# A change to a kernel

A Trainium2 kernel in raw Bass. Each change is traced through the code before it is run; then its result is given, and at the end why.

## The inputs

From the reference program:

~~~python
kernel_name = 'mk_seq_postln_d1_jaxref_r8_8ce2a7'
~~~

The reference program's inputs, by name, type and shape:

~~~text
L0_attn_x: float32 [8, 256, 256]
L0_attn_Wq1: float32 [256, 256]
L0_attn_Wq2: float32 [256, 256]
L0_attn_Wk: float32 [256, 256]
L0_attn_Wv: float32 [256, 256]
L0_attn_Wlam: float32 [256, 16]
L0_attn_Wo: float32 [256, 256]
L0_ffn_router_weight: float32 [8, 256]
L0_ffn_sh_gate: float32 [1024, 256]
L0_ffn_sh_up: float32 [1024, 256]
L0_ffn_sh_down: float32 [256, 1024]
L0_ffn_r_gate: float32 [128, 256]
L0_ffn_r_up: float32 [128, 256]
L0_ffn_r_down: float32 [256, 128]
~~~

## The kernel

This version passes the check below. Parts that the changes do not touch are left out, as marked.

~~~python
from contextlib import ExitStack
import concourse.bass as bass
from concourse import mybir
P = 128
B, T, D = 8, 256, 256
HEADS = 16
HEAD_DIM = D // HEADS
QHEADS = 2 * HEADS
INTER, MOE_INTER, ROUTED = 1024, 128, 8
TT = T // P
DK = D // P
FF_UNITS = (INTER + MOE_INTER) // P
SHARED_UNITS = INTER // P
QK_BLOCKS = 3 * D // P
Q_BLOCKS = 2 * D // P
QK_JOBS = QK_BLOCKS // 2
BLOCK_HEADS = P // HEAD_DIM
PROJ_COLS = 4 * D + HEADS
Q_PARTS = (0, 0, 0, 1, 1, 2)
K_PARTS = (0, 1, 2, 0, 1, 0)
SLOTS = len(Q_PARTS)
K_RUNS = ((5, 1), (3, 2), (0, 3))
STACK_LOADS = SLOTS + len(K_RUNS)
STACK_ROWS = SLOTS * HEAD_DIM
MAX_PARTS = 2
GROUPS = 8
# ... lines 27 to 49 stand in the diff
W_ROUTER = W_OUT + 1
SCALE = float(HEAD_DIM) ** -0.5
NEG = -3.0e38
EPS = 1e-5
RSQRT_SEED = float(0x5F3759DF - 0x400000)
F32 = mybir.dt.float32
F32R = mybir.dt.float32r
BF16 = mybir.dt.bfloat16
I32 = mybir.dt.int32
# ... lines 59 to 61 left out
def build_layer(nc, x, xT, w_proj, w_out, w_gu, w_down, w_router, out):
    with ExitStack() as ctx:
        def sb(name, shape, dt=F32):
            return ctx.enter_context(nc.sbuf_tensor(name, shape, dt))
        def sem(name):
            return ctx.enter_context(nc.semaphore(name))
# ... lines 68 to 76 left out
        xt_raw = sb("xt_raw", [P, DK, T])
        xt_hi, xt_lo = sb("xt_hi", [P, DK, T], F32R), sb("xt_lo", [P, DK, T], F32R)
        parts = sb("parts", [P, 3, QK_BLOCKS, T], BF16)
        rest = sb("rest", [P, QK_JOBS, 2 * T])
# ... lines 81 to 88 left out
        yv = sb("yv", [P, GROUPS, T])
        recip = sb("recip", [P, 3, HEADS])
        y1 = sb("y1", [P, TT, D])
        y2 = sb("y2", [P, TT, D])
        yT_hi, yT_lo = sb("yT_hi", [P, DK, T], F32R), sb("yT_lo", [P, DK, T], F32R)
        x_in = sb("x_in", [P, TT, D])
        z1 = sb("z1", [P, TT, D])
        x1 = sb("x1", [P, TT, D])
        x1T_hi, x1T_lo = sb("x1T_hi", [P, DK, T], F32R), sb("x1T_lo", [P, DK, T], F32R)
# ... lines 98 to 103 stand in the diff
        h_hi, h_lo = sb("h_hi", [P, FF_UNITS, T], F32R), sb("h_lo", [P, FF_UNITS, T], F32R)
        logitT = sb("logitT", [ROUTED, T])
        top8 = sb("top8", [P, TT, 8])
        comb = sb("comb", [P, 6, TT])
        z2 = sb("z2", [P, TT, D])
        out_t = sb("out_t", [P, TT, D])
        prob_flat = prob[:, :, :, :].rearrange("p a b c -> p (a b c)")
        wp_raw = prob_flat[:, 0:DK * PROJ_COLS].rearrange("p (k n) -> p k n", k=DK)
        wo_raw, wr_raw = z1[:, :, :], z2[:, :, 0:P]
        gu_cols = 2 * FF_UNITS * P
        yv_cols = GROUPS * T
        GU_PIECES = ((1, slice(0, gu_cols), prob_flat[:, DK * PROJ_COLS:DK * PROJ_COLS + gu_cols]),
                     (0, slice(0, yv_cols), yv[:, :, :].rearrange("p g t -> p (g t)")),
                     (0, slice(yv_cols, gu_cols), out_t[:, 0, 0:gu_cols - yv_cols]))
# ... lines 118 to 121 left out
        def proj_chunk(c):
            return slice(c * 2 * P, (c + 1) * 2 * P if c < QK_JOBS else PROJ_COLS)
        ring = [ctx.enter_context(nc.psum_tensor(f"ring{k}", [P, 512], F32)) for k in range(RING)]
        ybank = [ctx.enter_context(nc.psum_tensor(f"ybank{k}", [P, 512], F32)) for k in range(2)]
        misc = ctx.enter_context(nc.psum_tensor("misc", [P, 512], F32))
# ... lines 127 to 138 left out
        xt_hi_done, xt_lo_done = sem("xt_hi_done"), sem("xt_lo_done")
        qk_full, qk_h_done, qk_rest_done, qk_m_done, qk_l_done = (sem(n) for n in ("qk_full", "qk_h_done", "qk_rest_done", "qk_m_done", "qk_l_done"))
        v_full, v_copied, v_done = sem("v_full"), sem("v_copied"), sem("v_done")
        s_full, max_done = sem("s_full"), sem("max_done")
        maxT_full, max_h_done, max_l_done = sem("maxT_full"), sem("max_h_done"), sem("max_l_done")
        t_full, exp_done, causal_done, pv_full, yv_done = (sem(n) for n in ("t_full", "exp_done", "causal_done", "pv_full", "yv_done"))
        y1_full, y2_full, y1_done, y2_done, y_done = (sem(n) for n in ("y1_full", "y2_full", "y1_done", "y2_done", "y_done"))
        yT_full, yT_hi_done, yT_lo_done, wo_full, z1_done = (sem(n) for n in ("yT_full", "yT_hi_done", "yT_lo_done", "wo_full", "z1_done"))
        x1_done, x1T_full, x1T_hi_done, x1T_lo_done, residual_done = (sem(n) for n in ("x1_done", "x1T_full", "x1T_hi_done", "x1T_lo_done", "residual_done"))
        attn_step = sem("attn_step")
        gu_full, gate_th_done, gate_done, h_done, h_hi_done, h_lo_done = (sem(n) for n in ("gu_full", "gate_th_done", "gate_done", "h_done", "h_hi_done", "h_lo_done"))
# ... lines 150 to 160 stand in the diff
        @block.sync
        def _(sp):
            def load_xt(b):
                if not is_first(b):
                    sp.wait_ge(xt_hi_done, b)
                    sp.wait_ge(xt_lo_done, b)
                    own_wait(sp)
                sp.dma_start(xt_raw[:, :, :], xT[b].rearrange("(k p) t -> p k t", p=P)).then_inc(xt_loaded, 16)
            def store_part(b, n, p):
                sp.wait_ge((qk_h_done, qk_m_done, qk_l_done)[p], b * QK_JOBS + n + 1)
# ... lines 171 to 176 left out
            def load_stacks(b, p):
                sp.wait_ge(parts_stored[p], (b + 1) * (16 * QK_JOBS))
# ... lines 179 to 185 left out
            def load_max(b):
                for p, made in enumerate((max_h_done, max_l_done)):
                    sp.wait_ge(made, b + 1)
                    sp.dma_start(q_stack[STACK_ROWS + p:STACK_ROWS + p + 1, :, :, :], max_parts[:, p, :]).then_inc(max_loaded, 16)
            def load_x(b):
                if not is_first(b):
# ... lines 192 to 194 left out
            def store_out(b):
                sp.wait_ge(out_done, (b + 1) * TT)
                own_wait(sp)
                sp.dma_start(out[b].rearrange("(t p) d -> p t d", p=P), out_t[:, :, :]).then_inc(out_stored, 16)
            def iteration(i, has_next=True, has_last=True):
                if has_next and not is_first(i):
                    load_xt(i + 1)
                load_x(i)
                if has_next:
                    store_parts(i + 1, range(QK_JOBS - 1))
                load_max(i)
                if has_next:
                    store_parts(i + 1, range(QK_JOBS - 1, QK_JOBS))
                if is_first(i):
                    for n, (units, raw) in enumerate(DOWN_PIECES):
                        sp.dma_start(raw, w_down.rearrange("(n p) d -> p n d", p=P)[:, units, :]).then_inc(wd_loaded[n], 16)
                if has_last:
                    store_out(i - 2)
                if has_next:
# ... lines 214 to 232 left out
            iteration(0, has_last=False)
            iteration(1, has_last=False)
            with sp.Fori(2, B - 1) as i:
                iteration(i)
            iteration(B - 1, has_next=False)
# ... lines 238 to 241 left out
        def _(pool):
            pool.memset(z2[:, :, :], 0.0).then_inc(consts_made, 1)
# ... lines 244 to 247 left out
            pool.memset(ident_b[:, :], 0.0).then_inc(const_step, 1)
            pool.memset(mask_b[:, :], 0.0).then_inc(const_step, 1)
            pool.memset(v_ones[:, :, :, HEAD_DIM:V_COLS], 0.0).then_inc(const_step, 1)
            pool.wait_ge(const_step, 5)
            for m in (ident, ident_b):
                pool.affine_select(out=m[:, :], in_=m[:, :], compare_op=ALU.not_equal, fill=1.0, base=0,
                                   pattern=[[-1, P]], channel_multiplier=1).then_inc(consts_made, 1)
# ... lines 255 to 260 stand in the diff
                for n in jobs:
                    pool.wait_ge(qk_m_done, b * QK_JOBS + n + 1)
                    view = "p (b t) -> p b t"
                    pool.tensor_tensor(parts[:, 2, 2 * n:2 * n + 2, :], rest[:, n, :].rearrange(view, b=2),
                                       parts[:, 1, 2 * n:2 * n + 2, :], ALU.subtract).then_inc(qk_l_done, 1)
            def split_weight(n, lo, raw, hi):
                pool.wait_ge(mlp_w_hi_done, n)
                pool.tensor_tensor(lo, raw, hi.bitcast(F32), ALU.subtract).then_inc(mlp_w_lo_done, 1)
            def h_rests(b, units):
                for n in units:
                    pool.wait_ge(h_hi_done, b * FF_UNITS + n + 1)
                    pool.tensor_tensor(h_lo[:, n, :], h_full[:, n % RING, :], h_hi[:, n, :].bitcast(F32),
                                       ALU.subtract).then_inc(h_lo_done, 1)
            def causal(b, groups):
                for g in groups:
                    first = prob[:, g % RING, 0:2, :].rearrange("p x (h q) -> p (x h) q", h=2)[:, :, 0:P]
                    last = prob[:, g % RING, 2, :].rearrange("p (h q) -> p h q", q=P)
                    for units, v in ((2, first), (3, last)):
                        pool.wait_ge(exp_done, b * T_UNITS + 3 * g + units)
                        own_wait(pool)
# ... lines 281 to 286 stand in the diff
                if has_next:
                    third_parts(i + 1, range(QK_JOBS - 1))
# ... lines 289 to 300 stand in the diff
                    for n, (units, raw) in enumerate(DOWN_PIECES):
                        split_weight(W_GATE_UP + n + 1, wd_lo[:, units, :], raw, wd_hi[:, units, :])
            third_parts(0)
            iteration(0, True, False)
            iteration(1, True, True)
            with pool.Fori(2, B - 1) as i:
                iteration(i, True, True)
            iteration(B - 1, False, True)
            h_rests(B - 1, range(FF_UNITS))
        @block.scalar
        def _(act):
            def copy(o, i):
                return nc.scalar.activation(o, i, ACT.Copy)
            def split_xt(b):
                act.wait_ge(xt_loaded, (b + 1) * 16)
                copy(xt_hi[:, :, :], xt_raw[:, :, :]).then_inc(xt_hi_done, 1)
            def first_part(b, n):
                act.wait_ge(qk_full, b * QK_JOBS + n + 1)
                copy(parts[:, 0, 2 * n:2 * n + 2, :], qk_bank(b, n)[:, :].rearrange("p (b t) -> p b t", b=2)).then_inc(qk_h_done, 1)
            def second_part(b, n):
                act.wait_ge(qk_rest_done, b * QK_JOBS + n + 1)
                copy(parts[:, 1, 2 * n:2 * n + 2, :], rest[:, n, :].rearrange("p (b t) -> p b t", b=2)).then_inc(qk_m_done, 1)
            def values(b, t):
                act.wait_ge(v_full, b * TT + t + 1)
                copy(v_ones[:, t, :, 0:HEAD_DIM], ring[1 + t][:, 0:D].rearrange("p (h d) -> p h d", h=HEADS)).then_inc(v_copied, 1)
                act.activation(lam_th[:, t, :], ring[1 + t][:, D:D + HEADS], ACT.Tanh, scale=0.5).then_inc(v_done, 1)
            def max_first(b):
                act.wait_ge(maxT_full, b + 1)
                if not is_first(b):
                    act.wait_ge(max_loaded, b * (16 * MAX_PARTS))
                copy(max_parts[:, 0, :], misc[0:QHEADS, 0:T]).then_inc(max_h_done, 1)
            def exps(b, g, units=range(3)):
                for u in units:
                    act.wait_ge(t_full, b * T_UNITS + 3 * g + u + 1)
                    if u == 0 and g >= RING:
                        act.wait_ge(pv_full, b * GROUPS + g - RING + 1)
                    act.activation(prob[:, g % RING, u, :], ring[u][:, :], ACT.Exp, scale=SCALE).then_inc(exp_done, 1)
            def gate_tanh(b, n):
                act.wait_ge(gu_full, b * FF_UNITS + n + 1)
                if is_first(b) and n == 0:
# ... lines 341 to 343 left out
                act.activation(gate_t[:, n % RING, :], ff[n % 2][:, 0:T], ACT.Tanh, scale=0.5).then_inc(gate_th_done, 1)
# ... lines 345 to 353 left out
                    if n > 0:
                        h_first(b, n - 1)
            def yT_first(b):
                act.wait_ge(yT_full, b + 1)
                copy(yT_hi[:, :, :], misc[:, :].rearrange("p (k t) -> p k t", k=DK)).then_inc(yT_hi_done, 1)
            def residual(b):
                act.wait_ge(x1_done, (b + 1) * TT)
# ... lines 361 to 366 stand in the diff
            def router(b, bank=ff[0]):
                act.wait_ge(logitT_full, b + 1)
                copy(logitT[:, :], bank[0:ROUTED, 0:T]).then_inc(logitT_done, 1)
            def router_exp(b):
                act.wait_ge(router_step, b * ROUTER_STEPS + 1)
                act.activation(comb[:, 1, :], comb[:, 0, :], ACT.Exp).then_inc(top_exp_done, 1)
            def iteration(i, has_next=True, has_prev=True):
                if has_next:
                    split_xt(i + 1)
                    for p in range(2):
                        act.wait_ge(parts_stored[p], (i + 1) * (16 * QK_JOBS))
                for u in range(S_UNITS):
                    if is_first(i) and u == QK_AT[0] + 3:
                        for n, (k, cols, raw) in enumerate(GU_PIECES):
                            split_weight(wg_hi[:, k, cols], raw, wg_loaded[n], mlp_w_hi_done)
# ... lines 382 to 390 stand in the diff
                            router(i - 1)
                        if u == LOGIT_AT + 1:
                            router_exp(i - 1)
                if has_prev and TANH_FIRST:
                    mlp_units(i - 1, FF_LAST_MAX)
                max_first(i)
                if has_prev:
# ... lines 398 to 405 stand in the diff
                if has_prev:
                    h_first(i - 1, FF_MAX[-1])
                exps(i, 1)
# ... lines 409 to 414 stand in the diff
                        split_weight(wd_hi[:, units, :], raw, wd_loaded[n], mlp_w_hi_done)
                if has_prev:
                    residual(i - 1)
                    mlp_units(i - 1, FF_Y0)
                    mlp_units(i - 1, FF_Y1)
                if has_next:
                    values(i + 1, 0)
                yT_first(i)
                if has_prev:
                    mlp_units(i - 1, FF_YT)
                if has_next:
                    values(i + 1, 1)
                if has_prev:
# ... lines 428 to 431 left out
            split_xt(0)
            for c in range(QK_JOBS):
                split_weight(wp_hi[:, :, proj_chunk(c)], wp_raw[:, :, proj_chunk(c)], wp_loaded[c])
                if c > 0:
                    first_part(0, c - 1)
            split_weight(wp_hi[:, :, proj_chunk(QK_JOBS)], wp_raw[:, :, proj_chunk(QK_JOBS)], wp_loaded[QK_JOBS])
            second_part(0, 0)
            first_part(0, QK_JOBS - 1)
            for n in range(1, QK_JOBS):
                second_part(0, n)
            act.wait_ge(consts_made, CONSTS)
            for t in range(TT):
                values(0, t)
            split_weight(wo_hi[:, :, :], wo_raw, wo_loaded)
            split_weight(wr_hi[:, :, :], wr_raw, wr_loaded)
            iteration(0, has_prev=False)
            iteration(1)
# ... lines 449 to 454 stand in the diff
            router_exp(B - 1)
            mlp_units(B - 1, range(1, FF_UNITS))
            residual(B - 1)
            h_first(B - 1, FF_UNITS - 1)
        @block.tensor
        def _(pe):
            def product(o, lhs_hi, lhs_lo, rhs_hi, rhs_lo, first, last):
                pe.matmul(o, lhs_lo, rhs_hi, start=first, stop=False)
                pe.matmul(o, lhs_hi, rhs_lo, start=False, stop=False)
                return pe.matmul(o, lhs_hi, rhs_hi, start=False, stop=last)
            def qk_job(b, n):
                if n == 0:
                    pe.wait_ge(xt_hi_done, b + 1)
                    pe.wait_ge(xt_lo_done, b + 1)
                if is_first(b):
# ... lines 470 to 476 stand in the diff
                    else:
                        pe.wait_ge(z1_done, b - 1)
                for h in range(2):
                    f = slice((2 * n + h) * P, (2 * n + h + 1) * P)
                    for k in range(DK):
                        mm = product(qk_bank(b, n)[:, h * T:(h + 1) * T], wp_hi[:, k, f], wp_lo[:, k, f],
                                     xt_hi[:, k, :], xt_lo[:, k, :], k == 0, k == DK - 1)
                mm.then_inc(qk_full, 1)
            def v_job(b, t):
                q = slice(t * P, (t + 1) * P)
                w = slice(3 * D, PROJ_COLS)
                for k in range(DK):
                    mm = product(ring[1 + t][:, 0:D + HEADS], xt_hi[:, k, q], xt_lo[:, k, q], wp_hi[:, k, w], wp_lo[:, k, w],
# ... lines 490 to 498 left out
            def s_unit(b, u):
                if u == 0:
                    if not is_first(b):
                        pe.wait_ge(exp_done, b * T_UNITS - RING + 1)
                elif u < RING:
# ... lines 504 to 519 left out
            def max_job(b, has_prev):
                pe.wait_ge(max_done, b * S_UNITS + S_UNITS)
                if has_prev:
                    pe.wait_ge(x1T_lo_done, b)
                for t in range(TT):
                    mm = pe.transpose(misc[0:QHEADS, t * P:(t + 1) * P], neg_max[:, t, :], ident[:, :])
# ... lines 526 to 538 left out
                        for j in range(2):
                            n = 2 * g + j
                            mm = pe.matmul(ring[u][:, j * T:(j + 1) * T].rearrange("p (h q) -> p h q", h=2), k_head(rows, n, slice(P, T)),
                                           q_pair(rows, n, slice(P, T)), start=True, stop=True)
                    mm.then_inc(t_full, 1)
            def pv_group(b, g, has_next):
                bank = ybank[g % 2]
# ... lines 546 to 552 stand in the diff
                    pe.wait_ge(y2_done, b * TT)
                for t in range(TT):
                    pe.wait_ge(causal_done, b * (2 * GROUPS) + 2 * g + t + 1)
                    for j in range(4):
                        if t == 0:
                            p = prob[:, g % RING, j // 2, (j % 2) * T:(j % 2 + 1) * T]
                        else:
# ... lines 560 to 562 left out
                mm.then_inc(pv_full, 1)
            def y_jobs(b, t):
                for k, (done, full) in enumerate(((y1_done, y1_full), (y2_done, y2_full))):
                    if t == 0:
                        pe.wait_ge(yv_done, b * GROUPS + (k + 1) * (GROUPS // 2))
                        pe.wait_ge(yv_done, b * GROUPS + GROUPS - 1 + k)
                    else:
                        pe.wait_ge(done, b * TT + t)
# ... lines 571 to 578 stand in the diff
                        mm = pe.transpose(misc[:, k * T + t * P:k * T + (t + 1) * P], y1[:, t, k * P:(k + 1) * P], ident[:, :])
                mm.then_inc(yT_full, 1)
            def wo_job(b):
                pe.wait_ge(yT_hi_done, b + 1)
                pe.wait_ge(yT_lo_done, b + 1)
                pe.wait_ge(y1_done, (b + 1) * TT)
                if is_first(b):
                    pe.wait_ge(w_hi_done, W_OUT)
                    pe.wait_ge(w_lo_done, W_OUT)
                for t in range(TT):
                    q = slice(t * P, (t + 1) * P)
                    for k in range(DK):
                        mm = product(ybank[0][:, t * D:(t + 1) * D], yT_hi[:, k, q], yT_lo[:, k, q], wo_hi[:, k, :], wo_lo[:, k, :],
                                     k == 0, k == DK - 1)
                mm.then_inc(wo_full, 1)
            def x1T_job(b):
                pe.wait_ge(yT_lo_done, b + 1)
                for t in range(TT):
                    pe.wait_ge(x1_done, b * TT + t + 1)
                    for k in range(DK):
                        mm = pe.transpose(misc[:, k * T + t * P:k * T + (t + 1) * P], x1[:, t, k * P:(k + 1) * P], ident[:, :])
                mm.then_inc(x1T_full, 1)
            def gu_units(b, units, router_first=True):
                for n in units:
# ... lines 603 to 615 left out
                    if is_first(b) and n == 0:
# ... lines 617 to 623 left out
            def router_job(b, bank=ff[0]):
                pe.wait_ge(x1T_hi_done, b + 1)
                pe.wait_ge(x1T_lo_done, b + 1)
                if not is_first(b):
# ... lines 628 to 634 left out
            def logit_job(b, bank=ff[1]):
                if not is_first(b):
# ... lines 637 to 642 left out
            def down(bank, t, units, first, last):
                for n in units:
                    q = slice(t * P, (t + 1) * P)
                    mm = product(bank[:, t * D:(t + 1) * D], h_hi[:, n, q], h_lo[:, n, q], wd_hi[:, n, :], wd_lo[:, n, :],
                                 n == first, n == last)
                return mm
            def shared_chunk(b, c, bank=ff[1]):
# ... lines 650 to 653 left out
                elif bank is not ff[1]:
# ... lines 655 to 666 left out
            def iteration(i, has_next=True, has_prev=True, has_last=True):
                pe.wait_ge(stack_loaded, (i + 1) * (16 * STACK_LOADS))
                for u in range(S_UNITS):
                    s_unit(i, u)
                    if has_next and u in QK_AT:
                        qk_job(i + 1, QK_AT.index(u))
                    if has_last and u in SHARED_AT:
                        shared_chunk(i - 2, SHARED_AT.index(u))
                    if has_prev and u == X1T_AT:
                        x1T_job(i - 1)
                    if has_prev and u == ROUTER_AT:
                        router_job(i - 1)
                    if has_last and u == ROUTED_AT:
                        routed_job(i - 2)
                    if has_prev and u == LOGIT_AT:
                        logit_job(i - 1)
                if has_prev:
                    gu_units(i - 1, FF_LAST_MAX)
                max_job(i, has_prev)
                if has_prev:
                    gu_units(i - 1, FF_MAX)
                pe.wait_ge(max_loaded, (i + 1) * (16 * MAX_PARTS))
                for g in range(GROUPS + 2):
                    if g < GROUPS:
# ... lines 691 to 696 stand in the diff
                if has_prev:
                    gu_units(i - 1, FF_Y0)
                y_jobs(i, 1)
                if has_prev:
# ... lines 701 to 707 stand in the diff
                    v_job(i + 1, 1)
                wo_job(i)
            for n in range(QK_JOBS):
                qk_job(0, n)
            pe.wait_ge(w_hi_done, W_PROJ)
            pe.wait_ge(w_lo_done, W_PROJ)
            for t in range(TT):
                v_job(0, t)
            pe.wait_ge(consts_made, CONSTS)
            iteration(0, has_prev=False, has_last=False)
            iteration(1, has_last=False)
# ... lines 719 to 721 left out
            iteration(B - 1, has_next=False)
# ... lines 723 to 727 left out
            router_job(B - 1, ybank[1])
            gu_units(B - 1, range(0, 1), router_first=False)
            logit_job(B - 1, ybank[0])
# ... lines 731 to 735 left out
        def _(dve):
            def stepper(semaphore, done):
                count = [done]
                def step(ins):
                    count[0] = count[0] + 1
                    ins.then_inc(semaphore, 1)
                def settle():
# ... lines 743 to 762 stand in the diff
                for t in range(TT):
# ... lines 764 to 774 stand in the diff
            def qk_rest(b, n):
                dve.wait_ge(qk_h_done, b * QK_JOBS + n + 1)
                dve.tensor_tensor(rest[:, n, :].rearrange("p (b t) -> p b t", b=2), qk_bank(b, n)[:, :].rearrange("p (b t) -> p b t", b=2),
                                  parts[:, 0, 2 * n:2 * n + 2, :], ALU.subtract).then_inc(qk_rest_done, 1)
            def row_max(b, u):
                dve.wait_ge(s_full, b * S_UNITS + u + 1)
                if u < QHEADS // 4:
# ... lines 782 to 787 left out
            def max_second(b):
                dve.wait_ge(max_h_done, b + 1)
                dve.tensor_tensor(max_parts[:, 1, :], misc[0:QHEADS, 0:T], max_parts[:, 0, :], ALU.subtract).then_inc(max_l_done, 1)
            def mlp_unit(b, n):
                dve.wait_ge(gate_th_done, b * FF_UNITS + n + 1)
                dve.scalar_tensor_tensor(gate_t[:, n % RING, :], gate_t[:, n % RING, :], 1.0, ff[n % 2][:, 0:T], ALU.add,
                                         ALU.mult).then_inc(gate_done, 1)
# ... lines 795 to 797 left out
                dve.scalar_tensor_tensor(h_full[:, n % RING, :], gate_t[:, n % RING, :], 0.5, ff[n % 2][:, T:2 * T], ALU.mult,
                                         ALU.mult).then_inc(h_done, 1)
            def evacuate_pv(b, g):
                dve.wait_ge(pv_full, b * GROUPS + g + 1)
                dve.tensor_copy(yv[:, g, :], ybank[g % 2][:, 0:T]).then_inc(yv_done, 1)
            def normalize_y(b, t, step, settle):
# ... lines 804 to 808 left out
                step(dve.reciprocal(recip[:, 0, :], heads(ybank[0])[:, :, HEAD_DIM]))
                dve.wait_ge(y2_full, b * TT + t + 1)
                step(dve.reciprocal(recip[:, 1, :], heads(ybank[1])[:, :, HEAD_DIM]))
                settle()
                step(dve.tensor_tensor(recip[:, 2, :], recip[:, 1, :], lam[:, t, :], ALU.mult))
                view = "p (h d) -> p h d"
                dve.tensor_tensor(y1[:, t, :].rearrange(view, h=HEADS), heads(ybank[0])[:, :, 0:HEAD_DIM], wide(recip[:, 0, :]),
                                  ALU.mult).then_inc(y1_done, 1)
                settle()
                dve.tensor_tensor(y2[:, t, :].rearrange(view, h=HEADS), heads(ybank[1])[:, :, 0:HEAD_DIM], wide(recip[:, 2, :]),
                                  ALU.mult).then_inc(y2_done, 1)
                dve.wait_ge(y1_done, b * TT + t + 1)
                dve.wait_ge(y2_done, b * TT + t + 1)
                dve.tensor_tensor(y1[:, t, :], y1[:, t, :], y2[:, t, :], ALU.subtract).then_inc(y_done, 1)
            def yT_second(b):
                dve.wait_ge(yT_hi_done, b + 1)
                dve.tensor_tensor(yT_lo[:, :, :], misc[:, :].rearrange("p (k t) -> p k t", k=DK), yT_hi[:, :, :].bitcast(F32),
                                  ALU.subtract).then_inc(yT_lo_done, 1)
            def add_input(b):
                dve.wait_ge(wo_full, b + 1)
                dve.wait_ge(x_loaded, (b + 1) * 16)
                dve.tensor_tensor(z1[:, :, :], ybank[0][:, :].rearrange("p (t d) -> p t d", t=TT), x_in[:, :, :], ALU.add).then_inc(z1_done, 1)
                dve.wait_ge(z1_done, b + 1)
            def x1T_second(b):
                dve.wait_ge(x1T_hi_done, b + 1)
                dve.tensor_tensor(x1T_lo[:, :, :], misc[:, :].rearrange("p (k t) -> p k t", k=DK), x1T_hi[:, :, :].bitcast(F32),
                                  ALU.subtract).then_inc(x1T_lo_done, 1)
            def router_top(b, step, bank=ff[1]):
# ... lines 837 to 841 left out
                step(dve.tensor_tensor(comb[:, 0, :], top8[:, :, 1], top8[:, :, 0], ALU.subtract))
            def router_sum(b, step, settle):
                dve.wait_ge(top_exp_done, b + 1)
                step(dve.tensor_scalar(comb[:, 2, :], comb[:, 1, :], 1.0, None, ALU.add))
                settle()
                step(dve.reciprocal(comb[:, 3, :], comb[:, 2, :]))
                settle()
                step(dve.tensor_tensor(comb[:, 4, :], comb[:, 1, :], comb[:, 3, :], ALU.mult))
                settle()
                step(dve.tensor_tensor(comb[:, 5, :], comb[:, 3, :], comb[:, 4, :], ALU.add))
            def add_shared(b, bank=ff[1]):
                dve.wait_ge(shared_full, b + 1)
                dve.wait_ge(residual_done, b + 1)
                dve.tensor_tensor(z2[:, :, :], bank[:, :].rearrange("p (t d) -> p t d", t=TT), z2[:, :, :], ALU.add).then_inc(z2_shared_done, 1)
            def add_routed(b, bank=ff[0]):
                dve.wait_ge(routed_full, b + 1)
                dve.wait_ge(z2_shared_done, b + 1)
                dve.wait_ge(router_step, (b + 1) * ROUTER_STEPS)
                for t in range(TT):
# ... lines 861 to 870 stand in the diff
                norm2 = stepper(norm2_step, (i - 2) * LN_STEPS)
# ... lines 872 to 889 stand in the diff
                        if u - 1 == SHARED_AT[-1]:
                            add_shared(i - 2)
                        if u - 1 == ROUTED_AT:
# ... lines 893 to 901 stand in the diff
                max_second(i)
                attn[0](dve.tensor_scalar(lam[:, :, :], lam_th[:, :, :], 0.5, 0.5, ALU.mult, ALU.add))
                if has_prev:
                    if not H_FIRST:
# ... lines 906 to 916 stand in the diff
                        dve.wait_ge(mlp_w_lo_done, W_GATE_UP)
# ... lines 918 to 924 stand in the diff
                            second_norm_end(i - 2, *norm2)
                normalize_y(i, 0, *attn)
                if has_prev:
                    for n in FF_Y0:
                        mlp_unit(i - 1, n)
                normalize_y(i, 1, *attn)
                if has_prev:
# ... lines 932 to 934 left out
                if has_prev:
# ... lines 936 to 938 left out
                norm_stats(0, z1, *attn)
            def split_weight(n, lo, raw, hi):
                dve.wait_ge(w_hi_done, n)
                dve.tensor_tensor(lo, raw, hi.bitcast(F32), ALU.subtract).then_inc(w_lo_done, 1)
            dve.sem_inc(z2_done, TT)
            split_xt(0)
            for c in range(QK_JOBS):
                split_weight(c + 1, wp_lo[:, :, proj_chunk(c)], wp_raw[:, :, proj_chunk(c)], wp_hi[:, :, proj_chunk(c)])
                if c > 0:
                    qk_rest(0, c - 1)
            split_weight(W_PROJ, wp_lo[:, :, proj_chunk(QK_JOBS)], wp_raw[:, :, proj_chunk(QK_JOBS)], wp_hi[:, :, proj_chunk(QK_JOBS)])
            qk_rest(0, QK_JOBS - 1)
            split_weight(W_OUT, wo_lo[:, :, :], wo_raw, wo_hi[:, :, :])
            split_weight(W_ROUTER, wr_lo[:, :, :], wr_raw, wr_hi[:, :, :])
            iteration(0, has_prev=False, has_last=False)
            iteration(1, has_last=False)
# ... lines 955 to 965 stand in the diff
            last_router = stepper(router_step, (B - 1) * ROUTER_STEPS)
            router_top(B - 1, last_router[0], ybank[0])
            norm2 = stepper(norm2_step, (B - 2) * LN_STEPS)
            for n in range(FF_UNITS):
                mlp_unit(B - 1, n)
# ... lines 971 to 977 stand in the diff
                    second_norm_end(B - 2, *norm2)
# ... lines 979 to 985 stand in the diff
_OUT = ((B, T, D), "float32")
def kernel(**inputs):
    import numpy as np
    import concourse.bacc as bacc
    from concourse.bass_utils import run_bass_kernel_spmd
    a = {n[len("L0_"):]: np.asarray(v) for n, v in inputs.items()}
    gate = np.concatenate([a["ffn_sh_gate"], a["ffn_r_gate"]]).reshape(FF_UNITS, 1, P, D)
# ... lines 993 to 1008 left out
~~~

## The check

Each version is built for the chip and then run in the instruction-level simulator with its race detector on. The run must end, and the outputs must be finite and agree with the reference within bounds. A version can fail by a data race, a semaphore race, a deadlock, NaN or inf, wrong values, a read of memory that it has not written, or a refusal by the build. The simulator fills memory that was never written with NaN and refuses most reads of bytes that still belong to an earlier tile.

## Change 1, to the kernel above

~~~diff
--- before.py
+++ after.py
@@ -27,23 +27,23 @@
 CONSTS = 5
 ROUTER_STEPS = 5
 NEWTON = 3
-NORM_STATS_STEPS = 2 * TT + 3
-LN_STEPS = NORM_STATS_STEPS + (TT + 1) * NEWTON
+LN_STEPS = 2 * TT + 3 + (TT + 1) * NEWTON
+NORM1_STEPS = LN_STEPS + 1
 V_COLS = 32
 RING = 3
 S_UNITS = QHEADS // 4 + QHEADS // 2
 T_UNITS = 3 * GROUPS
 DOWN_CHUNKS = 4
-QK_AT = (8, 13, 20)
+QK_AT = (8, 14)
+QK_LAST_GROUP = 1
 SHARED_AT = (1, 3, 5, 7)
 X1T_AT = 11
 ROUTER_AT, LOGIT_AT = 16, 19
 ROUTED_AT = 18
 FF_LAST_MAX, FF_MAX, FF_SCORES, FF_Y0, FF_Y1, FF_YT = range(0, 1), range(1, 5), range(5, 6), range(6, 7), range(7, 8), range(8, 9)
-SPLIT_AT = 5
 TANH_FIRST = True
 H_FIRST = True
-QK_REST_AT = 2
+APPLY_AT = 7
 PROJ_CHUNKS = QK_JOBS + 1
 W_PROJ = PROJ_CHUNKS
 W_OUT = W_PROJ + 1
@@ -98,6 +98,7 @@
         ln_stats = sb("ln_stats", [P, 2, TT, 6])
         ln_mv = sb("ln_mv", [P, 2, TT, 2])
         ln_t = sb("ln_t", [P, 2, 3, TT])
+        ln_shift = sb("ln_shift", [P, TT])
         ln_i = sb("ln_i", [P, 2, TT], I32)
         gate_t = sb("gate_t", [P, RING, T])
         h_full = sb("h_full", [P, RING, T])
@@ -150,11 +151,11 @@
         logitT_full, logitT_done, logit_full, top_done, top_exp_done = (sem(n) for n in ("logitT_full", "logitT_done", "logit_full", "top_done", "top_exp_done"))
         shared_full, routed_full, z2_shared_done, z2_done, out_done = (sem(n) for n in ("shared_full", "routed_full", "z2_shared_done", "z2_done", "out_done"))
         router_step, norm2_step = sem("router_step"), sem("norm2_step")
-        ATTN_STEPS = 1 + 3 * TT + LN_STEPS
+        ATTN_STEPS = 1 + 3 * TT + NORM1_STEPS
         def is_first(b):
             return isinstance(b, int) and b == 0
         def qk_bank(b, n):
-            return misc if is_first(b) and n == QK_JOBS - 1 else ybank[(n + 1) % 2]
+            return (ybank[1], ybank[0], misc)[n]
         def own_wait(eng):
             eng.sem_inc(wait_passed, 1)
         block = ctx.enter_context(nc.Block())
@@ -255,6 +256,9 @@
             pool.affine_select(out=mask_b[:, :], in_=mask_b[:, :], compare_op=ALU.is_ge, fill=NEG, base=0,
                                pattern=[[-1, P]], channel_multiplier=1).then_inc(consts_made, 1)
             pool.memset(v_ones[:, :, :, HEAD_DIM:HEAD_DIM + 1], 1.0).then_inc(consts_made, 1)
+            def split_xt(b):
+                pool.wait_ge(xt_hi_done, b + 1)
+                pool.tensor_tensor(xt_lo[:, :, :], xt_raw[:, :, :], xt_hi[:, :, :].bitcast(F32), ALU.subtract).then_inc(xt_lo_done, 1)
             def third_parts(b, jobs=range(QK_JOBS)):
                 if not is_first(b):
                     pool.wait_ge(parts_stored[2], b * (16 * QK_JOBS))
@@ -281,6 +285,8 @@
                         pool.affine_select(out=v, in_=v, compare_op=ALU.is_ge, fill=0.0, base=0,
                                            pattern=[[0, 4], [1, P]], channel_multiplier=-1).then_inc(causal_done, 1)
             def iteration(i, has_next, has_prev):
+                if has_next:
+                    split_xt(i + 1)
                 if is_first(i):
                     for n, (k, cols, raw) in enumerate(GU_PIECES):
                         split_weight(n + 1, wg_lo[:, k, cols], raw, wg_hi[:, k, cols])
@@ -289,12 +295,13 @@
                 last = FF_MAX[-1]
                 if has_prev:
                     h_rests(i - 1, range(last))
+                causal(i, range(0, 1))
+                if has_prev:
+                    h_rests(i - 1, range(last, last + 1))
+                causal(i, range(1, QK_LAST_GROUP + 2))
                 if has_next:
                     third_parts(i + 1, range(QK_JOBS - 1, QK_JOBS))
-                causal(i, range(0, 1))
-                if has_prev:
-                    h_rests(i - 1, range(last, last + 1))
-                causal(i, range(1, GROUPS))
+                causal(i, range(QK_LAST_GROUP + 2, GROUPS))
                 if has_prev:
                     h_rests(i - 1, range(last + 1, FF_UNITS))
                 if is_first(i):
@@ -361,6 +368,13 @@
                 if not is_first(b):
                     act.wait_ge(out_done, b * TT)
                 copy(z2[:, :, :], x1[:, :, :]).then_inc(residual_done, 1)
+            def first_norm(b):
+                act.wait_ge(attn_step, (b + 1) * ATTN_STEPS)
+                if not is_first(b):
+                    act.wait_ge(residual_done, b)
+                for t in range(TT):
+                    act.activation(x1[:, t, :], z1[:, t, :], ACT.Identity, bias=ln_shift[:, t:t + 1],
+                                   scale=ln_t[:, 0, 1, t:t + 1]).then_inc(x1_done, 1)
             def x1T_first(b):
                 act.wait_ge(x1T_full, b + 1)
                 copy(x1T_hi[:, :, :], misc[:, :].rearrange("p (k t) -> p k t", k=DK)).then_inc(x1T_hi_done, 1)
@@ -382,9 +396,11 @@
                     if has_next:
                         if u in QK_AT:
                             first_part(i + 1, QK_AT.index(u))
-                        if u - 2 in QK_AT[:-1]:
+                        if u - 2 in QK_AT:
                             second_part(i + 1, QK_AT.index(u - 2))
                     if has_prev:
+                        if u == APPLY_AT:
+                            first_norm(i - 1)
                         if u == X1T_AT:
                             x1T_first(i - 1)
                         if u == ROUTER_AT:
@@ -398,8 +414,6 @@
                     if not TANH_FIRST:
                         mlp_units(i - 1, FF_LAST_MAX)
                     mlp_units(i - 1, FF_MAX)
-                if has_next:
-                    second_part(i + 1, QK_JOBS - 1)
                 if is_first(i):
                     act.wait_ge(mlp_w_lo_done, 1)
                 exps(i, 0)
@@ -409,6 +423,10 @@
                 if has_prev:
                     gate_tanhs(i - 1, FF_SCORES)
                 for g in range(2, GROUPS):
+                    if has_next and g == QK_LAST_GROUP + 1:
+                        first_part(i + 1, QK_JOBS - 1)
+                    if has_next and g == QK_LAST_GROUP + 2:
+                        second_part(i + 1, QK_JOBS - 1)
                     exps(i, g)
                 if is_first(i):
                     for n, (units, raw) in enumerate(DOWN_PIECES):
@@ -449,6 +467,7 @@
             with act.Fori(2, B - 1) as i:
                 iteration(i)
             iteration(B - 1, has_next=False)
+            first_norm(B - 1)
             x1T_first(B - 1)
             router(B - 1, ybank[1])
             mlp_units(B - 1, range(1))
@@ -470,7 +489,7 @@
                     pe.wait_ge(w_hi_done, n + 1)
                     pe.wait_ge(w_lo_done, n + 1)
                 elif n == QK_JOBS - 1:
-                    pe.wait_ge(qk_rest_done, b * QK_JOBS + 1)
+                    pe.wait_ge(max_l_done, b)
                 elif not isinstance(b, int) or b > 1:
                     if n == 0:
                         pe.wait_ge(y2_done, (b - 1) * TT)
@@ -546,7 +565,7 @@
                 if g >= 2:
                     pe.wait_ge(yv_done, b * GROUPS + g - 1)
                 elif has_next:
-                    pe.wait_ge(qk_rest_done, (b + 2) * QK_JOBS - g)
+                    pe.wait_ge(qk_rest_done, (b + 1) * QK_JOBS + 2 - g)
                 elif g == 0:
                     pe.wait_ge(z1_done, b)
                 else:
@@ -571,8 +590,11 @@
                     for j in range(4):
                         mm = pe.transpose(ybank[k][:, j * P:(j + 1) * P], yv[:, 4 * k + j, t * P:(t + 1) * P], ident[:, :])
                     mm.then_inc(full, 1)
-            def yT_job(b):
-                pe.wait_ge(max_l_done, b + 1)
+            def yT_job(b, has_next):
+                if has_next:
+                    pe.wait_ge(qk_rest_done, (b + 2) * QK_JOBS)
+                else:
+                    pe.wait_ge(max_l_done, b + 1)
                 for t in range(TT):
                     pe.wait_ge(y_done, b * TT + t + 1)
                     for k in range(DK):
@@ -691,6 +713,8 @@
                         t_group(i, g)
                     if g == 0 and has_prev:
                         gu_units(i - 1, FF_SCORES)
+                    if g == QK_LAST_GROUP and has_next:
+                        qk_job(i + 1, QK_JOBS - 1)
                     if g >= 2:
                         pv_group(i, g - 2, has_next)
                 y_jobs(i, 0)
@@ -701,7 +725,7 @@
                     gu_units(i - 1, FF_Y1)
                 if has_next:
                     v_job(i + 1, 0)
-                yT_job(i)
+                yT_job(i, has_next)
                 if has_prev:
                     gu_units(i - 1, FF_YT)
                 if has_next:
@@ -743,20 +767,22 @@
                     dve.wait_ge(semaphore, count[0])
                 return step, settle
             def norm_stats(which, z, step, settle):
-                stats, mv = ln_stats[:, which], ln_mv[:, which]
-                half_var, r, seed = ln_t[:, which, 0, :], ln_t[:, which, 1, :], ln_i[:, which, :]
-                for t in range(TT):
-                    step(dve.bn_stats(stats[:, t, :], z[:, t, :]))
+                for t in range(TT):
+                    step(dve.bn_stats(ln_stats[:, which, t, :], z[:, t, :]))
+            def norm_mean(which, step, settle):
                 settle()
                 own_wait(dve)
                 for t in range(TT):
-                    step(dve.bn_aggr(mv[:, t, :], stats[:, t, :]))
-                settle()
-                step(dve.tensor_scalar(half_var, mv[:, :, 1], EPS, 0.5, ALU.add, ALU.mult))
-                settle()
-                step(dve.tensor_scalar(seed, half_var.bitcast(I32), 1, None, ALU.logical_shift_right))
-                settle()
-                step(dve.tensor_scalar(r.bitcast(I32), seed, -1.0, RSQRT_SEED, ALU.mult, ALU.add))
+                    step(dve.bn_aggr(ln_mv[:, which, t, :], ln_stats[:, which, t, :]))
+            def norm_half(which, step, settle):
+                settle()
+                step(dve.tensor_scalar(ln_t[:, which, 0, :], ln_mv[:, which, :, 1], EPS, 0.5, ALU.add, ALU.mult))
+            def norm_seed(which, step, settle):
+                seed = ln_i[:, which, :]
+                settle()
+                step(dve.tensor_scalar(seed, ln_t[:, which, 0, :].bitcast(I32), 1, None, ALU.logical_shift_right))
+                settle()
+                step(dve.tensor_scalar(ln_t[:, which, 1, :].bitcast(I32), seed, -1.0, RSQRT_SEED, ALU.mult, ALU.add))
             def norm_newton(which, step, settle):
                 half_var, r, a = ln_t[:, which, 0, :], ln_t[:, which, 1, :], ln_t[:, which, 2, :]
                 settle()
@@ -764,11 +790,18 @@
                     step(dve.scalar_tensor_tensor(a[:, t:t + 1], r[:, t:t + 1], r[:, t:t + 1], half_var[:, t:t + 1], ALU.mult, ALU.mult))
                 settle()
                 step(dve.scalar_tensor_tensor(r, a, 1.5, r, ALU.subtract, ALU.mult, reverse0=True))
-            def norm_apply(which, z, y, y_sem, step, settle):
-                settle()
-                for t in range(TT):
-                    dve.tensor_scalar(y[:, t, :], z[:, t, :], ln_mv[:, which, t, 0:1], ln_t[:, which, 1, t:t + 1], ALU.subtract,
-                                      ALU.mult).then_inc(y_sem, 1)
+            def first_norm_step(n, step, settle):
+                if n == 0:
+                    norm_mean(0, step, settle)
+                elif n == 1:
+                    norm_half(0, step, settle)
+                elif n == 2:
+                    norm_seed(0, step, settle)
+                elif n < NEWTON + 3:
+                    norm_newton(0, step, settle)
+                else:
+                    settle()
+                    step(dve.scalar_tensor_tensor(ln_shift[:, :], ln_mv[:, 0, :, 0], -1.0, ln_t[:, 0, 1, :], ALU.mult, ALU.mult))
             def split_xt(b):
                 dve.wait_ge(xt_hi_done, b + 1)
                 dve.tensor_tensor(xt_lo[:, :, :], xt_raw[:, :, :], xt_hi[:, :, :].bitcast(F32), ALU.subtract).then_inc(xt_lo_done, 1)
@@ -861,10 +894,18 @@
                     dve.scalar_tensor_tensor(z2[:, t, :], bank[:, t * D:(t + 1) * D], comb[:, 5, t:t + 1], z2[:, t, :], ALU.mult,
                                              ALU.add).then_inc(z2_done, 1)
                 dve.wait_ge(z2_done, (b + 2) * TT)
+            def second_norm_start(step, settle):
+                norm_stats(1, z2, step, settle)
+                norm_mean(1, step, settle)
+                norm_half(1, step, settle)
+                norm_seed(1, step, settle)
             def second_norm_end(b, step, settle):
                 if not is_first(b):
                     dve.wait_ge(out_stored, (b + 1) * 16)
-                norm_apply(1, z2, out_t, out_done, step, settle)
+                settle()
+                for t in range(TT):
+                    dve.tensor_scalar(out_t[:, t, :], z2[:, t, :], ln_mv[:, 1, t, 0:1], ln_t[:, 1, 1, t:t + 1], ALU.subtract,
+                                      ALU.mult).then_inc(out_done, 1)
             def iteration(i, has_next=True, has_prev=True, has_last=True):
                 attn = stepper(attn_step, i * ATTN_STEPS)
                 router_steps = stepper(router_step, (i - 1) * ROUTER_STEPS)
@@ -872,18 +913,12 @@
                 if has_next:
                     dve.wait_ge(qk_l_done, (i + 1) * QK_JOBS)
                 if has_prev:
-                    before = stepper(attn_step, i * ATTN_STEPS - LN_STEPS + NORM_STATS_STEPS)
+                    before = stepper(attn_step, i * ATTN_STEPS - NORM1_STEPS + TT)
                 for u in range(S_UNITS):
                     row_max(i, u)
-                    if has_next and u == SPLIT_AT:
-                        split_xt(i + 1)
                     if has_prev:
-                        if u < NEWTON:
-                            norm_newton(0, *before)
-                        if u == NEWTON:
-                            if has_last:
-                                dve.wait_ge(residual_done, i - 1)
-                            norm_apply(0, z1, x1, x1_done, *before)
+                        if u < NEWTON + 4:
+                            first_norm_step(u, *before)
                         if u - 2 == X1T_AT:
                             x1T_second(i - 1)
                     if has_last:
@@ -893,9 +928,7 @@
                             add_routed(i - 2)
                     if has_prev and u - 1 == LOGIT_AT:
                         router_top(i - 1, router_steps[0])
-                    if has_prev and u - 3 == LOGIT_AT:
-                        router_sum(i - 1, *router_steps)
-                    if has_next and u - 1 in QK_AT[:-1]:
+                    if has_next and u - 1 in QK_AT:
                         qk_rest(i + 1, QK_AT.index(u - 1))
                 if has_prev and H_FIRST:
                     mlp_unit(i - 1, 0)
@@ -906,11 +939,11 @@
                         mlp_unit(i - 1, 0)
                     for n in FF_MAX:
                         mlp_unit(i - 1, n)
-                        if has_next and n == QK_REST_AT:
-                            qk_rest(i + 1, QK_JOBS - 1)
+                        if n == FF_MAX[0]:
+                            router_sum(i - 1, *router_steps)
                     for n in FF_SCORES:
                         mlp_unit(i - 1, n)
-                elif has_next:
+                if has_next:
                     qk_rest(i + 1, QK_JOBS - 1)
                 for g in range(GROUPS):
                     if g == 0 and is_first(i):
@@ -918,7 +951,7 @@
                     evacuate_pv(i, g)
                     if has_last:
                         if g == 0:
-                            norm_stats(1, z2, *norm2)
+                            second_norm_start(*norm2)
                         elif g <= NEWTON:
                             norm_newton(1, *norm2)
                         elif g == NEWTON + 1:
@@ -955,11 +988,9 @@
             with dve.Fori(2, B - 1) as i:
                 iteration(i)
             iteration(B - 1, has_next=False)
-            first = stepper(attn_step, B * ATTN_STEPS - LN_STEPS + NORM_STATS_STEPS)
-            for _ in range(NEWTON):
-                norm_newton(0, *first)
-            dve.wait_ge(residual_done, B - 1)
-            norm_apply(0, z1, x1, x1_done, *first)
+            first = stepper(attn_step, B * ATTN_STEPS - NORM1_STEPS + TT)
+            for n in range(NEWTON + 4):
+                first_norm_step(n, *first)
             x1T_second(B - 1)
             add_shared(B - 2)
             add_routed(B - 2, ring[1])
@@ -971,7 +1002,7 @@
                 if n == 0:
                     router_sum(B - 1, *last_router)
                 if n == 1:
-                    norm_stats(1, z2, *norm2)
+                    second_norm_start(*norm2)
                 if 1 < n < NEWTON + 2:
                     norm_newton(1, *norm2)
                 if n == NEWTON + 2:
@@ -979,7 +1010,7 @@
             add_shared(B - 1, ring[0])
             add_routed(B - 1, ring[2])
             norm2 = stepper(norm2_step, (B - 1) * LN_STEPS)
-            norm_stats(1, z2, *norm2)
+            second_norm_start(*norm2)
             for _ in range(NEWTON):
                 norm_newton(1, *norm2)
             second_norm_end(B - 1, *norm2)
~~~

### Trace

1. Hunks in order.
- Constants: LN_STEPS, new NORM1_STEPS, QK_AT (8, 14), QK_LAST_GROUP 1, APPLY_AT 7.
- New `ln_shift` [P, TT]; ATTN_STEPS uses NORM1_STEPS; `qk_bank` gives ybank1, ybank0, misc.
- Pool: new `split_xt`; third-part job 2 moves after `causal` group 2.
- ACT: `first_norm` writes x1 and increments x1_done; QK job 2 copies move before `exps` 2 and 3.
- PE: new waits in `qk_job`, `pv_group`, `yT_job`; job 2 issues at g == 1.
- DVE: norm split into `first_norm_step` 0 to 6; `split_xt` leaves the loop; `router_sum` moves after MLP unit 1; `qk_rest` job 2 runs in every has_next iteration; the tail follows.

2. Step counts. TT=2 and NEWTON=3 give LN_STEPS = 4+3+9 = 16. The second norm issues stats 2, mean 2, half 1, seed 2, Newton 9 = 16. The first adds the shift: 17. ATTN_STEPS = 1+6+17 = 24. Each iteration issues lam 1, normalize 3+3 and stats 2, ending at 24i+9. The next `before` starts at 24(i+1)-17+2 = 24i+9. Steps n=0..6 add 2+1+2+9+1 = 15, reaching 24(i+1). The counts agree.

3. Can ACT's `attn_step` wait be met by another increment? `first_norm(i-1)` waits for 24i, and the next increment is lam, after `max_second(i)`. That function waits `max_h_done` from `max_first(i)`, which ACT issues after u=7 and the norm. So lam cannot precede the wait. For B-1 the wait is 24B, with no later increment.

4. Values of the first norm. `ln_shift` = (mean * -1) * r, from `ln_mv[:, 0, :, 0]` and `ln_t[:, 0, 1, :]`, both [P, 2]. The activation computes r*z + shift = (z-mean)*r. ACTIVATE takes scale and bias as per-partition [P,1] operands, as the Trainium skill's "ScalarE: Activation LUTs" states, and identity has a 1-ULP budget. Both operands are fp32 in SBUF. Each DVE read of a fresh result has a `settle()` before it, shift included.

5. Is x1 free when ACT writes it? Its readers are `x1T_job(b-1)`, whose x1T_full ACT already waited for in `x1T_first`, and ACT's `residual(b-1)`, closed by `act.wait_ge(residual_done, b)`. Next, z1 is overwritten by `add_input(i)`, which waits wo_full; PE reaches `wo_job(i)` after `x1T_job(i-1)`, which waited for both x1_done values. The same chain protects `ln_shift` and r until iteration i+1. The removed DVE wait on residual_done guarded only the old x1 write; `add_shared` keeps its own.

6. Could DOWN_PIECES stage raw weights in x1, with Pool still reading at ACT's first write? That definition is left out, as are lines 341 to 343, 932 to 934 and 936 to 938. It stays undecided and carries no verdict.

7. Pool `split_xt(i+1)`. It writes xt_lo, last read by PE in `v_job(i, 1)`. Pool waits xt_hi_done i+2, incremented by an ACT copy issued after `values(i, 1)` waited v_full. The write is therefore ordered after PE's read. xt_raw is reloaded only after xt_hi_done and xt_lo_done reach b. Both input and output are SBUF, legal on Pool.
xt_lo_done now has two incrementers: DVE once for block 0, then Pool. Pool's first needs xt_hi_done 2, hence xt_loaded 32, hence `load_xt(1)`, which waited xt_lo_done 1. The increments are ordered.

8. misc in iteration i. `x1T_job(i-1)` at u=11 waits yT_lo_done. `max_job` waits x1T_lo_done i. `qk_job(i+1, 2)` waits max_l_done i+1, met only after `max_second(i)`, itself after ACT's read. ACT `first_part` reads, then DVE `qk_rest` after qk_h_done. `yT_job` waits qk_rest_done 3(i+2), exactly all jobs of block i+1. For i=0 that is 6. Without a next block it waits max_l_done i+1. So misc never has two engines at once.

9. ybanks. `pv_group` g=0 uses ybank0, held by job 1: wait 3(i+1)+2. g=1 uses ybank1, held by job 0: wait 3(i+1)+1. Both are exact. Job 0 of a later block waits y2_done 2i and job 1 waits z1_done i, covering the previous readers. For b=1 those waits are skipped, but `stack_loaded` requires all of block 0's parts, so its `qk_rest` reads are over.

10. Is there a cycle around job 2? PE: t_group 0, GU unit 5, t_group 1, job 2, t_group 2, pv 0. ACT: exps 0, h_first, exps 1, tanh 5, first_part, exps 2, second_part, exps 3. DVE: units 1 to 5, qk_rest 2, evacuate 0. t_group 1 needs only group 0's exps; first_part needs job 2; second_part needs DVE, which needs tanh 5 and first_part. exps 3 waits pv 0, which needs causal 0 and the earlier qk_rest counts. Pool finishes causal 2 after exps 2, then third_parts after second_part, and does not wait for exps 3 first. No cycle appears. SP runs `load_max(i)` before `store_parts(i + 1, range(QK_JOBS - 1, QK_JOBS))`, so max_loaded does not depend on job 2.

11. Buffers of job 2. parts 0 and 1 are free of their stores by ACT's parts_stored waits at (i+1)*48, and part 1 of Pool's read by DVE's qk_l_done wait of 3(i+1), which ACT's `second_part` follows through qk_rest_done; part 2 by Pool's b*48. rest is free by DVE's qk_l_done wait of 3(i+1). The stack-load waits are partly left out; a later job 2 only makes those loads later.

12. Early schedule. DVE step 6 follows row_max(6); ACT applies at u=7; PE needs x1_done at u=11 and ACT x1T_first at u=11. In iteration 0, Pool does split_xt(1) before the weight splits and needs only ACT's first instruction there; PE needs it at u=8. No inversion arises. Jobs 0 and 1 have second parts at u=10 and 16, and qk_rest at 9 and 15, before them.

13. `router_sum` after unit 1 waits top_exp_done, from ACT at u=20, before any FF_MAX tanh. comb[5] of the prior block was read by `add_routed(i-2)` at u=19. The count remains 1+4 = 5.

14. Tail: DVE starts at 24B-15 and makes 15 steps; ACT `first_norm(B - 1)` precedes `x1T_first(B - 1)`, with residual_done B-1 already produced by `residual(B - 2)`. `ln_shift` adds 8 bytes per partition; the total cannot be formed.

15. Weighing: the riskiest new access is ACT's x1 write, closed by `act.wait_ge(residual_done, b)` and the x1T_full wait; next is misc, closed by `pe.wait_ge(qk_rest_done, (b + 2) * QK_JOBS)`. No fault was found on the printed lines; doubt remains in the unprinted weight staging. The forecast is a pass.

Verdict before the run: it passes the check (chance of passing: 84 in 100).

### Result

The version passed the check.

## Why change 1 passed

A near version deadlocked:

~~~text
DeadlockException: Deadlock detected!
simulate(): machine quiescent with 64 timeline(s) still parked — deadlock:
  core 0 I-103: parked on SemWait { wait: SyncWait { sync_type: semaphore, id: 129, ant_name: Some("qk_h_done"), wait_mode: sem_ge_imm, wait_value: Some(4), wait_reg: None }, receive_overhead_ns: 0 }
  core 0 I-1501: parked on SemWait { wait: SyncWait { sync_type: semaphore, id: 127, ant_name: Some("xt_lo_done"), wait_mode: sem_ge_imm, wait_value: Some(2), wait_reg: None }, receive_overhead_ns: 29 }
~~~

From that version to this one:

~~~diff
--- before.py
+++ after.py
@@ -286,9 +286,10 @@
                                            pattern=[[0, 4], [1, P]], channel_multiplier=-1).then_inc(causal_done, 1)
             def iteration(i, has_next, has_prev):
+                if has_next:
+                    split_xt(i + 1)
                 if is_first(i):
                     for n, (k, cols, raw) in enumerate(GU_PIECES):
                         split_weight(n + 1, wg_lo[:, k, cols], raw, wg_hi[:, k, cols])
                 if has_next:
-                    split_xt(i + 1)
                     third_parts(i + 1, range(QK_JOBS - 1))
                 last = FF_MAX[-1]
~~~

The easiest place to break was Pool's order in iteration 0, because Pool now makes `xt_lo` for block 1. PE's `qk_job(1, 0)` at u=8 waits `pe.wait_ge(xt_lo_done, b + 1)`, value 2. Pool's weight split waits `pool.wait_ge(mlp_w_hi_done, n)`. ACT first feeds that semaphore at `u == QK_AT[0] + 3`, which is u=11, after `first_part(1, 0)` at u=8 has waited `qk_full` 4.

In the near version Pool put `split_weight` ahead of `split_xt(i + 1)`. Pool waited for ACT, ACT for PE's `qk_full`, and PE for the second `xt_lo_done`, which is Pool's first. The message shows the parked wait `xt_lo_done` 2, likely PE's. It also shows `qk_h_done` 4, which `first_part(1, 0)` never raised; that waiter is likely SP's first store of block 1. The message names the instructions only as `I-103` and `I-1501`, without their engines.

Here `split_xt(i + 1)` is first in Pool's iteration. It needs only `xt_hi_done` 2, from ACT's first work of iteration 0, so the ring never closes. The rule comes from the code: each engine runs its block in written order, so a producer placed behind a wait that depends on its own result deadlocks. The later moves of job 2 are closed by `pe.wait_ge(max_l_done, b)` and `pe.wait_ge(qk_rest_done, (b + 2) * QK_JOBS)`.

The trace in hindsight. The forecast was right. Step 12 decided it: it put Pool's `split_xt(1)` ahead of the weight splits and set that against PE's need at u=8, which is the very order the near version broke. It did not write out the return path through `mlp_w_hi_done` and ACT's u=11, so the ring stayed implicit. Steps 8 to 10 close the bank and job 2 risks, and the recount agrees: 24 attention steps, `qk_rest_done` 6 for block 0's `yT_job`. Step 6 rested on left-out lines about weight staging in `x1`, and step 11 partly on left-out stack loads; the pass settles both for the simulator only, and a chip was not run.

To carry over. When an operand's producer moves to another engine's queue, list every wait ahead of it there for the first iteration, and follow each one to see whether it depends on the consumer of that operand.
